# A change to a kernel

A Trainium2 kernel in raw Bass. Each change is traced through the code before it is run; then its result is given, and at the end why.

## The inputs

From the reference program:

~~~python
kernel_name = 'mk_perceiver_d2_seqx_r4_8350c2'
~~~

The reference program's inputs, by name, type and shape:

~~~text
x: float32 [32, 32, 256]
ctx_1024: float32 [32, 257, 256]
itok_BxS_8_8191: int32 [32, 32]
itok_BxS2_1_8191: int32 [32, 257]
mask_BxSxS2_if1: int32 [32, 32, 257]
L0_xattn_W_q: float32 [256, 256]
L0_xattn_W_k: float32 [256, 256]
L0_xattn_W_v: float32 [256, 256]
L0_xattn_W_o: float32 [256, 256]
L0_attn_w_qkv: float32 [256, 768]
L0_attn_b_qkv: float32 [768]
L0_attn_w_out: float32 [256, 256]
L0_attn_b_out: float32 [256]
L0_ffn_w_gate: float32 [768, 256]
L0_ffn_w_up: float32 [768, 256]
L0_ffn_w_down: float32 [256, 768]
L1_xattn_edge_index: int32 [2, 16]
L1_xattn_Wq: float32 [256, 256]
L1_xattn_bq: float32 [256]
L1_xattn_Wk: float32 [256, 256]
L1_xattn_bk: float32 [256]
L1_xattn_Wv: float32 [256, 256]
L1_xattn_bv: float32 [256]
L1_attn_lt_w_in: float32 [768, 256]
L1_attn_lt_b_in: float32 [768]
L1_attn_lt_w_out: float32 [256, 256]
L1_attn_lt_b_out: float32 [256]
L1_attn_st_w_in: float32 [768, 256]
L1_attn_st_b_in: float32 [768]
L1_attn_st_w_out: float32 [256, 256]
L1_attn_st_b_out: float32 [256]
L1_attn_protos: float32 [8, 256]
L1_attn_fus_w: float32 [256, 512]
L1_attn_fus_b: float32 [256]
L1_ffn_router_weight: float32 [256, 8]
L1_ffn_w1: float32 [8, 256, 704]
L1_ffn_w2: float32 [8, 352, 256]
~~~

## The kernel

This version passes the check below. Parts that the changes do not touch are left out, as marked.

~~~python
from contextlib import ExitStack
import math
import numpy as np
import concourse.bass as bass
from concourse import mybir
F32 = mybir.dt.float32
I32 = mybir.dt.int32
I16 = mybir.dt.int16
BF16 = mybir.dt.bfloat16
ALU = mybir.AluOpType
ACT = mybir.ActivationFunctionType
AX = mybir.AxisListType
NB, SQ, D, SK = 32, 32, 256, 257
NH, DH = 16, 16
P = 128
NT = NB * SQ // P
BT = P // SQ
KT = D // P
NG = NH // 4
FF = 768
FT = FF // P
QB = 32
NE, FE = 8, 352
FCH = [(0, 128), (128, 128), (256, 96)]
T_ALL = NT * P
MB = (2 * T_ALL - NE) // P + NE
XR = D + NE
ROUND = 1.5 * 2.0 ** 23
BIG = 3e38
FAR = 2.0 ** 16
LN_EPS = 1e-5
# ... lines 32 to 43 left out
def at_least(eng, sem, value):
    if isinstance(value, int) and value <= 0:
        return
    eng.wait_ge(sem, value)
# ... lines 48 to 53 left out
        self.start, self.per, self.first = self.base + self.n, per, first
# ... lines 55 to 64 left out
    def link(self, eng, ins):
        eng.wait_ge(self.sem, self.done(ins))
class Uses:
    def __init__(self, order):
        self.index, self.first = {}, {}
# ... lines 70 to 76 left out
    def __init__(self, tensor, at=0):
        self.tensor, self.at = tensor, at
# ... lines 79 to 83 left out
        piece = self.tensor[0:shape[0], self.at:self.at + held]
# ... lines 85 to 91 left out
def build(nc, a, out):
    with ExitStack() as ctx:
        def sb(name, shape, dt=F32, where=ctx):
            return where.enter_context(nc.sbuf_tensor(name, shape, dt))
        def sem(name):
            return ctx.enter_context(nc.semaphore(name))
        psum = ctx.enter_context(nc.psum_tensor("psum", [P, 8, 512], F32))
        bank = [psum[:, i, :] for i in range(8)]
# ... lines 100 to 144 left out
        ratio, cx, segment, tiles, first_own, second_own = [], [], [], [], [], []
# ... lines 146 to 161 left out
        self.last = cst[0:16, C_LAST:C_LAST + 16]
        self.half = cst[:, C_HALF:C_HALF + 16]
# ... lines 164 to 182 left out
        self.below = cst[:, E_BELOW:E_BELOW + P]
# ... lines 184 to 202 left out
def distance_attention(nc, block, a, sb_, own_sems, given_back, gone, sem, ratio_sem, psum, bank, c, cst, x, w, loaded, x_loaded, wn, late, early):
    with ExitStack() as own:
        def sb(name, shape, dt=F32):
            return sb_(name, shape, dt, own)
        PER = NBLK // (BT * (NT - 2))
        N = NT * BT
        round_by = sb("round_by", [P, 1])
# ... lines 210 to 218 left out
        bias = [sb(f"bias{i}", [P, NG, SK]) for i in range(2)]
# ... lines 220 to 222 left out
        prob = [sb(f"prob{i}", [P, NG, SK]) for i in range(2)]
        mx, negm = sb("mx", [P, BT, NG]), sb("negm", [P, BT, NG])
        esum, rden = [sb(f"esum{i}", [P, BT, NG]) for i in range(2)], sb("rden", [P, BT, NG])
        pT = [sb(f"pT{i}", [P, NG, 2, P]) for i in range(2)]
# ... lines 227 to 230 left out
        oT, xn, xT = sb("oT", [P, KT, P]), sb("xn", [P, D]), sb("xT", [P, KT, P])
        stat, mv, rstd = sb("stat", [P, 6]), sb("mv", [P, 2]), sb("rstd", [P, 1])
        veps = sb("veps", [P, 1])
# ... lines 234 to 239 left out
        st = Steps(sem("xa_dve_steps"))
# ... lines 241 to 246 left out
        negm_ready, p_ready = sem("negm_ready"), sem("p_ready")
        pt_full, pt_done = sem("pt_full"), [sem("pt0_done"), sem("pt1_done")]
        pv_done, keys_read = sem("pv_done"), sem("keys_read")
        var_ready, rstd_ready, xn_ready = sem("var_ready"), sem("rstd_ready"), sem("xn_ready")
# ... lines 251 to 264 left out
        ratio = RatioAttention(nc, lambda name, shape: (late if name[0:-1] in IN_LATE else early).take(shape),
                               lambda name: ratio_sem("ra_" + name), psum, bank, c, x, w, loaded)
# ... lines 267 to 293 left out
        def _(act):
# ... lines 295 to 310 left out
            def exps(n, g):
# ... lines 312 to 319 left out
                nc.scalar.activation(prob[n % 2][:, g, :], s_sb[n % 2][:, g, :], ACT.Exp,
                                     bias=negm[:, b, g:g + 1], accum_out=esum[t % 2][:, b, g:g + 1]) \
# ... lines 322 to 514 left out
        def _(dve):
# ... lines 516 to 519 left out
            def norm(t):
                dve.wait_ge(rstd_ready, t + 1)
                at_least(dve, misc_full, uses["xT", t - 1] if t > 0 else 0)
                nc.vector.tensor_scalar(xn[:], x[:, t, :], mv[:, 0:1], rstd[:], ALU.subtract, ALU.mult) \
                    .then_inc(xn_ready, 1)
# ... lines 525 to 552 left out
            def copy_turned(n):
# ... lines 554 to 558 left out
                dve.wait_ge(p_ready, 4 * n + 4)
# ... lines 560 to 564 left out
            def denominators(t):
                dve.wait_ge(p_ready, 4 * BT * (t + 1))
# ... lines 567 to 572 left out
            def own_heads_of(t):
# ... lines 574 to 576 left out
                src = oo[:].rearrange("p (n h q) -> p n h q", n=BT * KT, h=2)
# ... lines 578 to 656 left out
        def _(pool):
            nc.gpsimd.memset(round_by[:], ROUND).then_inc(round_set, 1)
            pool.wait_ge(round_set, 1)
            pool.wait_ge(cst_loaded, 16)
            def root(t):
                pool.wait_ge(var_ready, t + 1)
                nc.gpsimd.tensor_tensor(rstd[:], veps[:], c.half[:, 0:1], ALU.pow).then_inc(rstd_ready, 1)
# ... lines 664 to 708 left out
        ins = nc.tensor.transpose(dst[:, P * k:P * k + P], src[:, P * k:P * k + P], c.ident)
# ... lines 710 to 719 left out
        ins = nc.tensor.matmul(dst[:, 0:D], lhs_T[:, k, :], weight[:, k, :], start=(k == 0), stop=(k == n - 1))
    return ins
def spread_heads(eng, kbd, kT, head):
    src = kT[:].rearrange("p (b k) -> p b k", b=BT)
# ... lines 724 to 756 left out
def turn_blocks(nc, pT, prob):
    return nc.vector.transpose(pT[:].rearrange("p n q -> p (n q)"), prob[:].rearrange("p n k -> p (n k)"))
# ... lines 759 to 762 left out
        own, at = slice(SQ * h, SQ * h + SQ), DH * (h % 2)
        ins = nc.vector.tensor_tensor(
            o[own, :].rearrange("p (b i d) -> p i b d", b=BT, i=NG),
            shares(src)[own, :, :, at:at + DH],
            rden[own, :].rearrange("p (i b) -> p i b", b=BT).unsqueeze(3).broadcast_to([SQ, NG, BT, DH]), ALU.mult)
# ... lines 768 to 785 left out
class RatioAttention:
    def __init__(self, nc, sb, sem, psum, bank, c, x, w, loaded):
        xn, xT = [sb(f"xn{i}", [P, D]) for i in range(2)], [sb(f"xT{i}", [P, KT, P]) for i in range(3)]
        stat, mv = sb("stat", [P, 6]), [sb(f"mv{i}", [P, 2]) for i in range(2)]
        veps, rstd = [sb(f"veps{i}", [P, 1]) for i in range(2)], [sb(f"rstd{i}", [P, 1]) for i in range(2)]
# ... lines 791 to 795 left out
        square, inverse, num, prob, pT = ([sb(f"{name}{i}", [P, NH, SQ]) for i in range(2)]
# ... lines 797 to 799 left out
        s_banks, x_bank, qk_bank, v_bank, o_banks, y_bank = psum[:, 0:2, :], *bank[4:7], psum[:, 2:4, :], bank[7]
        eps, below = sb("eps", [P, 1]), [sb(f"below{i}", [P, 1]) for i in range(2)]
        st = Steps(sem("dve_steps"))
        below_ready = sem("below_ready")
        each_token = sb("each_token", [P, P])
        consts_set, marked, row_full, row_ready = sem("consts_set"), sem("marked"), sem("row_full"), sem("row_ready")
        var_ready, rstd_ready, xn_ready = sem("var_ready"), sem("rstd_ready"), sem("xn_ready")
# ... lines 807 to 811 left out
        sub_ready, p_ready, pT_ready = sem("sub_ready"), sem("p_ready"), sem("pT_ready")
        o_full, o_read, o_ready, oT_ready = sem("o_full"), sem("o_read"), sem("o_ready"), sem("oT_ready")
        y_full, y_done = sem("y_full"), sem("y_done")
# ... lines 815 to 817 left out
        def root(pool, n):
            pool.wait_ge(var_ready, n + 1)
            nc.gpsimd.tensor_tensor(rstd[n % 2][:], veps[n % 2][:], c.half[:, 0:1], ALU.pow).then_inc(rstd_ready, 1)
        def shift(pool, n):
            pool.wait_ge(rstd_ready, n + 1)
            nc.gpsimd.tensor_scalar(below[n % 2][:], mv[n % 2][:, 0:1], rstd[n % 2][:], -1.0, ALU.mult, ALU.mult) \
                .then_inc(below_ready, 1)
# ... lines 825 to 829 left out
        def pool_step(pool, u):
# ... lines 831 to 833 left out
            if there(u):
                pool.wait_ge(v_done, u + 1)
                at_least(pool, o_full, u - 1)
# ... lines 837 to 844 left out
            if there(u + 1):
                n = u + 1
                pool.wait_ge(s_read, n + 1)
                at_least(pool, p_ready, n - 1)
                for i, half in enumerate(HALVES):
                    pool.wait_ge(inverse_ready, 2 * n + i + 1)
                    nc.gpsimd.tensor_tensor(num[n % 2][:, half, :], square[n % 2][:, half, :],
                                            inverse[n % 2][:, half, :], ALU.mult).then_inc(ratio_ready, 1)
                    pool.wait_ge(ratio_ready, 2 * n + i + 1)
                    nc.gpsimd.tensor_tensor(num[n % 2][:, half, :], num[n % 2][:, half, :],
                                            c.causal.unsqueeze(1).broadcast_to([P, NH // 2, SQ]), ALU.add) \
                        .then_inc(masked_ready, 1)
        def act_own(act, n):
            act.wait_ge(o_full, n + 1)
            at_least(act, o_ready, n)
            nc.scalar.copy(sums[:].rearrange("p (i b) -> p i b", b=BT), shares(o_banks)[:, :, :, 32])
            for h in range(4):
                mine, at = slice(SQ * h, SQ * h + SQ), DH * (h % 2)
# ... lines 863 to 865 left out
        def act_norm(act, n):
            act.wait_ge(below_ready, n - 1)
            act.wait_ge(xn_ready, n)
            at_least(act, xT_full, n - 1)
            nc.scalar.activation(xn[n % 2][:], x[:, n, :], ACT.Identity, bias=below[n % 2][:], scale=rstd[n % 2][:]) \
                .then_inc(xn_ready, 1)
        def act_output(act, n):
            act.wait_ge(y_full, n + 1)
            nc.scalar.copy(x[:, n, :], y_bank[:, 0:D]).then_inc(y_done, 1)
        def act_exp(act, u):
            act.wait_ge(sub_ready, u + 1)
            at_least(act, pT_ready, u - 1)
            nc.scalar.activation(prob[u % 2][:], num[u % 2][:], ACT.Exp).then_inc(p_ready, 1)
        def act_step(act, u):
# ... lines 880 to 890 left out
            if there(u + 2):
# ... lines 892 to 894 left out
                for m in range(KT):
                    at = P * (KT + m)
                    ins = nc.scalar.activation(kT[:, m, :], qk_bank[:, at:at + P], ACT.Identity,
                                               bias=w["ra_bqk"][:, KT + m:KT + m + 1])
                ins.then_inc(k_ready, 1)
                at_least(act, s_full, n - 1)
                for m in range(KT):
                    at = P * m
                    nc.scalar.activation(q2T[n % 2][:, m, :], qk_bank[:, at:at + P], ACT.Square,
                                         bias=w["ra_bqk"][:, m:m + 1])
                    ins = nc.scalar.activation(qm2T[n % 2][:, m, :], qk_bank[:, at:at + P], ACT.Identity,
                                               bias=bq2[:, m:m + 1], scale=-2.0)
# ... lines 907 to 909 left out
            if there(u + 1):
# ... lines 911 to 913 left out
                nc.scalar.activation(in_banks(inverse[n % 2]), s_banks[:, :, D:2 * D], ACT.Identity, bias=eps[:]) \
                    .then_inc(den_ready, 1)
                nc.scalar.activation(in_banks(square[n % 2]), s_banks[:, :, 0:D], ACT.Square, scale=0.5) \
# ... lines 917 to 923 left out
                act_output(act, u - 1)
        def pe_start(pe):
            pe.wait_ge(loaded["ratio"], 16 * len(GROUPS["ratio"]))
            pe.wait_ge(consts_set, 1)
            for k in range(KT):
# ... lines 929 to 939 stand in the diff
                                       stop=(k == KT - 1), skip_group_check=True)
            ins.then_inc(y_full, 1)
        def pe_values(pe, u):
            pe.wait_ge(pT_ready, u + 1)
            pe.wait_ge(vbd_ready, u + 1)
            at_least(pe, o_read, u)
            weigh_values(nc, o_banks, pT[u % 2], vbd[u % 2], c).then_inc(o_full, 1)
        def pe_step(pe, u):
            if there(u + 3):
                n = u + 3
                pe.wait_ge(xn_ready, n + 1)
                at_least(pe, xT_done, n)
                turn_tokens(nc, x_bank, xn[n % 2], c).then_inc(xT_full, 1)
# ... lines 953 to 970 left out
            if there(u - 1):
                pe_output(pe, u - 1)
            if there(u):
                pe_values(pe, u)
        def norm_stats(dve, n):
            i = n % 2
            st.link(dve, nc.vector.bn_stats(stat[:], x[:, n, :]))
            at_least(dve, xn_ready, n - 1)
            st.link(dve, nc.vector.bn_aggr(mv[i][:], stat[:]))
            nc.vector.tensor_scalar(veps[i][:], mv[i][:, 1:2], LN_EPS, None, ALU.add).then_inc(var_ready, 1)
        def norm_apply(dve, n):
            i = n % 2
            dve.wait_ge(rstd_ready, n + 1)
            at_least(dve, xT_full, n - 1)
            nc.vector.tensor_scalar(xn[i][:], x[:, n, :], mv[i][:, 0:1], rstd[i][:], ALU.subtract, ALU.mult) \
                .then_inc(xn_ready, 1)
        def features(dve, n):
            dve.wait_ge(o_read, n + 1)
            st.link(dve, nc.vector.reciprocal(rden[:], sums[:]))
            nc.vector.tensor_tensor(
# ... lines 991 to 993 left out
                ALU.mult).then_inc(o_ready, 1)
            dve.wait_ge(o_ready, n + 1)
            at_least(dve, y_full, n - 1)
            to_features(nc, oT[n % 2], o).then_inc(oT_ready, 1)
        def off_maximum(dve, n):
            here = num[n % 2]
            for i, half in enumerate(HALVES):
                dve.wait_ge(masked_ready, 2 * n + i + 1)
                ins = nc.vector.tensor_reduce(mx[:, half], here[:, half, :], AX.X, ALU.max)
# ... lines 1003 to 1008 stand in the diff
            st.done(nc.vector.memset(each_token[:], 1.0))
            st.done(nc.vector.tensor_copy(wide[:], w["ra_bv"][:].broadcast_to([P, KT, P])))
            st.link(dve, nc.vector.tensor_scalar(bq2[:], w["ra_bqk"][:, 0:KT], -2.0, None, ALU.mult))
            dve.sem_inc(consts_set, 1)
        def dve_row(dve):
            dve.wait_ge(row_full, 1)
            nc.vector.tensor_tensor(row[:], qk_bank[:, 0:D], w["ra_bo"][:], ALU.add).then_inc(row_ready, 1)
        def dve_step(dve, u):
            if there(u - 1):
                features(dve, u - 1)
            if there(u):
                off_maximum(dve, u)
# ... lines 1021 to 1029 stand in the diff
                for half in HALVES:
                    nc.vector.reciprocal(inverse[n % 2][:, half, :], inverse[n % 2][:, half, :]) \
                        .then_inc(inverse_ready, 1)
        self.root, self.norm_stats, self.norm_apply = root, norm_stats, norm_apply
        self.pool_start, self.pe_start, self.dve_start, self.dve_row = pool_start, pe_start, dve_start, dve_row
# ... lines 1035 to 1057 stand in the diff
    unit, raw, squashed = sb("unit", [P, 1]), sb("raw", [P, 1]), sb("squashed", [P, 1])
# ... lines 1059 to 1064 stand in the diff
    act_steps = Steps(fsem("act_steps"))
    wt_full, wt_done = fsem("wt_full"), fsem("wt_done")
    veps_ready, rstd_ready = fsem("veps_ready"), fsem("rstd_ready")
    top_ready, top_turned = fsem("top_ready"), fsem("top_turned")
# ... lines 1069 to 1078 stand in the diff
    context = ContextAttention(nc, a, lambda name, shape: (wn_left if wn_left.has(shape) else shared).take(shape),
                               lambda name: sem("cx_" + name), bank, c, x, w, loaded, cx, Region(used_up))
    DOWN = [bank[7], bank[6]]
    def integers(piece):
        return piece.bitcast(I16).rearrange("p (n two) -> p n two", two=2)[:, :, 0]
    def piece_of(n):
        n %= 2 * FT
        return n // 2, n % 2
    def turned(copy, n):
        src = RING[n % len(RING)].rearrange("p (j o) -> p j o", j=4)
        if n < 6:
            dst = (w_gate_T, w_up_T)[n // 3]
            return copy(dst[:].rearrange("p k (o q) -> p (k o) q", q=P)[:, 4 * (n % 3):4 * (n % 3) + 4, :], src)
        i = n - 6
        return copy(w_down_T[:].rearrange("p f (o q) -> p (f o) q", q=P)[:, 4 * i:4 * i + 4, :], src)
    @block.sync
    def _(sp):
        sp.wait_ge(given_back, 1)
        sp.wait_ge(ratio.o_full, NT)
# ... lines 1098 to 1102 left out
            sp.dma_start(cx.rows[t][:], a["ctx_tiles"][t]).then_inc(cx.rows_loaded[t], 16)
        sp.wait_ge(wt_full, 9)
        context.rows_load(sp)
        sp.wait_ge(top_ready, O + 1)
        context.tiles_load(sp)
    @block.gpsimd
# ... lines 1109 to 1114 stand in the diff
            nc.gpsimd.tensor_tensor(rstd[:, at], veps[:, at], c.half[:, at], ALU.pow).then_inc(rstd_ready, 1)
        context.pool_start(pool)
        for u in range(-4, NT - 3):
            context.pool(pool, u)
        segment.pool_start(pool)
# ... lines 1120 to 1122 left out
    def _(act):
        def to_integers(piece, i):
            return nc.scalar.activation(piece, piece, ACT.Identity, bias=round_by[:], scale=inv[:, i:i + 1])
        def evict(n):
            act.wait_ge(gu_full, n + 1)
            m, h = piece_of(n)
            dst = (gate, up)[n // (2 * FT)]
            nc.scalar.copy(dst[:, m, 512 * h:512 * h + 512], bank[2 + n % 6][:]).then_inc(gu_done, 1)
        def turned_weights(first, count):
            for n in range(first, first + count):
                act.wait_ge(wt_full, n + 1)
                turned(nc.scalar.copy, n).then_inc(wt_done, 1)
        act.wait_ge(given_back, 1)
        ratio.act_own(act, NT - 2)
        turned_weights(0, 6)
        ratio.act_exp(act, NT - 1)
# ... lines 1139 to 1148 stand in the diff
            src = bank[i % 2][:].rearrange("p (j k t) -> p j k t", j=2, k=KT)
            for j in range(2):
                at = P * (2 * i + j)
                ins = nc.scalar.copy(xT[:, :, at:at + P], src[:, j, :, :])
            ins.then_inc(xT_done, 1)
        nc.scalar.activation(squashed[:], scale[:, X:X + 1], ACT.Sigmoid)
# ... lines 1155 to 1179 stand in the diff
                to_integers(gate[:, m, T // 4 * q:T // 4 * (q + 1)], O).then_inc(o_1, 1)
        for u in range(-3, NT + 1):
            context.act(act, u)
            if u >= NT - 2:
                segment.act(act, u - NT - 1)
    @block.tensor
    def _(pe):
# ... lines 1187 to 1193 left out
        def turn_weights(first, count):
            for n in range(first, first + count):
                at_least(pe, wt_done, n - len(RING) + 1)
                for j in range(4):
                    if n < 6:
                        i = 4 * (n % 3) + j
                        src = wgu[:, n // 3, :].rearrange("p (o k q) -> p k o q", o=FT, k=KT)[:, i // FT, i % FT, :]
                    else:
                        i = 4 * (n - 6) + j
                        src = wgu[:, 2, :].rearrange("p (o f q) -> p f o q", o=KT, f=FT)[:, i // KT, i % KT, :]
                    ins = nc.tensor.transpose(RING[n % len(RING)][:, P * j:P * j + P], src, c.ident)
                ins.then_inc(wt_full, 1)
        pe.wait_ge(given_back, 1)
        for done in (ratio.xT_done, ratio.qk_done, ratio.v_done, ratio.s_read):
            pe.wait_ge(done, NT)
# ... lines 1209 to 1218 stand in the diff
            at_least(pe, xT_done, i - 1)
            for j in range(2):
                ins = turn_tokens(nc, bank[i % 2][:, D * j:D * j + D], xn[:, 2 * i + j, :], c)
            ins.then_inc(xT_full, 1)
        for n in range(4 * FT):
# ... lines 1224 to 1232 left out
            if n == 2 * FT:
                spread_top(G)
        spread_top(U)
        spread_top(H)
# ... lines 1237 to 1241 left out
        spread_top(O)
# ... lines 1243 to 1247 left out
        for t in range(NT):
            at_least(pe, added, t - 1)
            for f in range(FT):
                if t % (NT // 4) == 0:
                    pe.wait_ge(o_ready, FT * (4 * t // NT) + f + 1)
                ins = nc.tensor.matmul(DOWN[t % 2][:, 0:D], gate[:, f, P * t:P * t + P], w_down_T[:, f, :],
                                       start=(f == 0), stop=(f == FT - 1))
            ins.then_inc(y_full, 1)
# ... lines 1256 to 1265 left out
        pe.wait_ge(context.y_done, NT)
    @block.vector
    def _(dve):
        def magnitude(i, n, piece):
            return nc.vector.tensor_reduce(peak[:, i, n:n + 1], piece, AX.XY if len(piece.shape) == 3 else AX.X,
                                           ALU.max, apply_absolute_value=True)
        def top_of(i, n):
            nc.vector.tensor_reduce(top[:, i:i + 1], peak[:, i, 0:n], AX.X, ALU.max).then_inc(top_ready, 1)
        def most_of(i):
            dve.wait_ge(top_turned, i + 1)
            nc.vector.tensor_reduce(most[0:1, i:i + 1], turned_top, AX.X, ALU.max).then_inc(most_ready, 1)
        def set_scale(i, by):
            dve.wait_ge(topall_full, i + 1)
            st.link(dve, nc.vector.tensor_scalar(scale[:, i:i + 1], topall, by, 1e-12, ALU.mult, ALU.max))
        def scales(i, unit_of=None):
            if unit_of is None:
                set_scale(i, 1.0 / 32767.0)
                nc.vector.reciprocal(inv[:, i:i + 1], scale[:, i:i + 1]).then_inc(scale_set[i], 1)
            else:
                set_scale(i, share[:, i:i + 1])
                st.link(dve, nc.vector.reciprocal(raw[:], scale[:, i:i + 1]))
                nc.vector.tensor_tensor(inv[:, i:i + 1], raw[:], unit_of, ALU.mult).then_inc(scale_set[i], 1)
        def stats_of(first, last):
            for t in range(first, last):
                ins = nc.vector.bn_stats(stats[:, t, :], x[:, t, :])
            st.link(dve, ins)
        def variance(i, first, last):
# ... lines 1293 to 1328 stand in the diff
            dve.wait_ge(gu_done, n + 1)
            m, h = piece_of(n)
            ins = magnitude(G, n, gate[:, m, 512 * h:512 * h + 512])
        st.link(dve, ins)
        top_of(G, 2 * FT)
# ... lines 1334 to 1355 stand in the diff
                st.link(dve, largest_up(FT - 1))
                top_of(U, FT)
        st.link(dve, ins)
        top_of(H, FT)
# ... lines 1360 to 1373 stand in the diff
        most_of(O)
        scales(O, unit[:])
        context.dve_consts(dve)
        segment.dve_row(dve)
        def rounded(q):
            for m in range(FT):
                dve.wait_ge(o_1, FT * q + m + 1)
                piece = gate[:, m, T // 4 * q:T // 4 * (q + 1)]
                nc.vector.tensor_scalar(piece, piece, ROUND, scale[:, O:O + 1], ALU.subtract, ALU.mult) \
                    .then_inc(o_ready, 1)
        def add(t):
            dve.wait_ge(y_full, t + 1)
# ... lines 1386 to 1407 left out
        for u in range(1, NT + 1):
# ... lines 1409 to 1412 left out
            if u in (3, 4):
                dve.wait_ge(context.y_done, u - 2)
# ... lines 1415 to 1420 left out
class ContextAttention:
    def __init__(self, nc, a, sb, sem, bank, c, x, w, loaded, cx, far_from):
        SCALE = D ** -0.5
        xn, xT = [sb(f"xn{i}", [P, D]) for i in range(2)], [sb(f"xT{i}", [P, KT, P]) for i in range(2)]
        stat, mv = sb("stat", [P, 6]), [sb(f"mv{i}", [P, 2]) for i in range(2)]
        veps, rstd = [sb(f"veps{i}", [P, 1]) for i in range(2)], [sb(f"rstd{i}", [P, 1]) for i in range(2)]
        far = [far_from.take([P, BT, KT, SK]) for i in range(2)], [far_from.take([P, BT, 2, D]) for i in range(2)]
        ctxT, rows = cx.turned + far[0], cx.rows + far[1]
        last = sb("last", [P, NT, D])
# ... lines 1430 to 1433 left out
        prob, esum = [sb(f"prob{i}", [P, SK]) for i in range(2)], [sb(f"esum{i}", [P, 1]) for i in range(2)]
        rden = [sb(f"rden{i}", [P, 1]) for i in range(2)]
        pT, mix, mixT = sb("pT", [P, 2, P]), sb("mix", [P, D]), sb("mixT", [P, KT, P])
        x_bank, k_bank, s_bank, p_bank, a_bank, m_bank, y_bank, c_bank = bank[0:8]
        st = Steps(sem("dve_steps"))
        consts_set, fold_full, fold_done, consts_done = (sem("consts_set"), sem("fold_full"), sem("fold_done"),
# ... lines 1440 to 1442 left out
        var_ready, rstd_ready, xn_ready = sem("var_ready"), sem("rstd_ready"), sem("xn_ready")
# ... lines 1444 to 1446 left out
        m_full, m_done, y_full, y_done = sem("m_full"), sem("m_done"), sem("y_full"), sem("y_done")
        bias_added = sem("bias_added")
        def rows_load(sp):
            for n in range(NT):
                sp.dma_start(last[:, n, :], a["ctx_rows"][n].unsqueeze(1).broadcast_to([BT, SQ, D])) \
# ... lines 1452 to 1462 left out
        def pool_step(pool, u):
            if there(u + 4):
                n = u + 4
                pool.wait_ge(var_ready, n + 1)
                nc.gpsimd.tensor_tensor(rstd[n % 2][:], veps[n % 2][:], c.half[:, 0:1], ALU.pow) \
                    .then_inc(rstd_ready, 1)
            if there(u + 3):
                n = u + 3
                pool.wait_ge(xn_ready, n + 1)
# ... lines 1472 to 1476 left out
        def act_step(act, u):
# ... lines 1478 to 1482 left out
            if there(u):
                act.wait_ge(nb_ready, u + 1)
                at_least(act, mix_ready, u - 1)
                nc.scalar.activation(prob[u % 2][:], s_bank[:, 0:SK], ACT.Exp, bias=nb[u % 2][:], scale=SCALE,
                                     accum_out=esum[u % 2][:]).then_inc(e_ready, 1)
            if there(u - 1):
                n = u - 1
                act.wait_ge(m_full, n + 1)
                at_least(act, y_full, n)
                nc.scalar.copy(mixT[:], m_bank[:, 0:D].rearrange("p (k t) -> p k t", k=KT)).then_inc(m_done, 1)
            if there(u + 2):
# ... lines 1494 to 1497 left out
                for m in range(KT):
                    nc.scalar.activation(qk[n % 2][:, m, :], k_bank[:, P * m:P * m + P], ACT.Identity,
                                         bias=column[:, m:m + 1])
                nc.scalar.activation(qb[n % 2][:], k_bank[:, D:D + 1], ACT.Identity, bias=offset[:], scale=SCALE) \
                    .then_inc(k_done, 1)
            if there(u):
                act.wait_ge(p_full, u + 1)
                at_least(act, a_full, u)
                nc.scalar.copy(pT[:], p_bank[:, 0:2 * P].rearrange("p (i t) -> p i t", i=2)).then_inc(p_done, 1)
        def pe_start(pe):
# ... lines 1508 to 1514 left out
            pe.wait_ge(consts_set, 1)
            first = True
            for i, (left, right) in enumerate(((w["cx_k"], w["cx_bq"]), (w["cx_q"], w["cx_bk"]))):
                for m in range(KT):
                    for k in range(KT):
                        nc.tensor.matmul(y_bank[:, KT * i + m:KT * i + m + 1], left[:, k, P * m:P * m + P],
                                         right[:, k:k + 1], start=first, stop=True, skip_group_check=True)
                        first = False
# ... lines 1523 to 1526 left out
        def pe_step(pe, u):
            if there(u + 3):
                n = u + 3
                pe.wait_ge(xn_ready, n + 1)
                at_least(pe, xT_done, n)
                turn_tokens(nc, x_bank, xn[n % 2], c).then_inc(xT_full, 1)
# ... lines 1533 to 1567 left out
            if there(u - 1):
# ... lines 1569 to 1571 left out
                project_tokens(nc, y_bank, mixT, w["cx_v"]).then_inc(y_full, 1)
# ... lines 1573 to 1582 left out
        def norm_stats(dve, n):
# ... lines 1584 to 1587 left out
            nc.vector.tensor_scalar(veps[i][:], mv[i][:, 1:2], LN_EPS, None, ALU.add).then_inc(var_ready, 1)
        def norm_apply(dve, n):
            i = n % 2
            dve.wait_ge(rstd_ready, n + 1)
            at_least(dve, xT_full, n - 1)
            nc.vector.tensor_scalar(xn[i][:], x[:, n, :], mv[i][:, 0:1], rstd[i][:], ALU.subtract, ALU.mult) \
                .then_inc(xn_ready, 1)
        def dve_start(dve):
            dve.wait_ge(loaded["cross"], 16 * len(GROUPS["cross"]))
            nc.vector.tensor_copy(bias_wide[:], w["cx_bq"][:].unsqueeze(2).broadcast_to([P, KT, P])) \
                .then_inc(consts_set, 1)
# ... lines 1599 to 1604 left out
        def dve_step(dve, u):
            if there(u + 1):
# ... lines 1607 to 1613 left out
                nc.vector.tensor_tensor(nb[i][:], qb[i][:], mx[:], ALU.subtract).then_inc(nb_ready, 1)
            if there(u - 1):
                n = u - 1
                dve.wait_ge(y_full, n + 1)
                dve.wait_ge(bias_added, n + 1)
                nc.vector.scalar_tensor_tensor(x[:, n, :], y_bank[:, 0:D], rden[n % 2][:], x[:, n, :], ALU.mult,
                                               ALU.add).then_inc(y_done, 1)
# ... lines 1621 to 1633 left out
        self.fold_done, self.consts_done, self.y_full = fold_done, consts_done, y_full
        self.y_done = y_done
class SegmentAttention:
    def __init__(self, nc, in_wn, in_shared, sem, psum, bank, c, x, w, loaded):
# ... lines 1638 to 1640 left out
        def sb(name, shape):
            return (in_wn if name in IN_WN or name[0:-1] in IN_WN else in_shared).take(shape)
        column, xT = in_shared.take([P, KT]), in_shared.take([P, NT, KT, P])
        self.turned, self.kept_end = xT, in_shared.at
        U = 2 * NT
        kinds = ("lt", "st")
        xn = [sb(f"xn{i}", [P, D]) for i in range(2)]
        stat, mv = sb("stat", [P, 6]), [sb(f"mv{i}", [P, 2]) for i in range(2)]
        veps, rstd = [sb(f"veps{i}", [P, 1]) for i in range(2)], [sb(f"rstd{i}", [P, 1]) for i in range(2)]
# ... lines 1650 to 1652 left out
        score, prob = [sb(f"score{i}", [P, NH, SQ]) for i in range(2)], [sb(f"prob{i}", [P, NH, SQ]) for i in range(2)]
        pT, mx = [sb(f"pT{i}", [P, NH, SQ]) for i in range(2)], sb("mx", [P, NH])
# ... lines 1655 to 1657 left out
        lmax, first, chosen = sb("lmax", [P, 1]), sb("first", [P, NE]), sb("chosen", [P, 1])
# ... lines 1659 to 1662 left out
        f_bank, v_bank, y_bank = bank[0], bank[1], bank[4]
# ... lines 1664 to 1667 left out
        y_part, others_part = y_bank[:, 0:D], y_bank[:, D:D + P]
        st = Steps(sem("dve_steps"))
        var_ready, rstd_ready, xn_ready = sem("var_ready"), sem("rstd_ready"), sem("xn_ready")
        consts_set, marked = sem("consts_set"), sem("marked")
# ... lines 1672 to 1674 left out
        y_full, y_ready, short_ready = sem("y_full"), sem("y_ready"), sem("short_ready")
# ... lines 1676 to 1678 left out
        p_ready, pT_ready = sem("p_ready"), sem("pT_ready")
        o_full, o_read, o_ready, oT_ready = sem("o_full"), sem("o_read"), sem("o_ready"), sem("oT_ready")
# ... lines 1681 to 1696 left out
        def root(pool, t):
            pool.wait_ge(var_ready, t + 1)
            nc.gpsimd.tensor_tensor(rstd[t % 2][:], veps[t % 2][:], c.half[:, 0:1], ALU.pow) \
                .then_inc(rstd_ready, 1)
# ... lines 1701 to 1708 left out
        def pool_step(pool, u):
# ... lines 1710 to 1718 left out
            if s == 1 and there(t + 1):
                pool.wait_ge(xn_ready, t + 2)
# ... lines 1721 to 1731 left out
        def act_own(act, n):
            act.wait_ge(o_full, n + 1)
# ... lines 1734 to 1740 left out
        def act_exp(act, n):
            act.wait_ge(sub_ready, n + 1)
            at_least(act, pT_ready, n - 1)
            nc.scalar.activation(prob[n % 2][:], score[n % 2][:], ACT.Exp).then_inc(p_ready, 1)
        def act_y(act, t):
            act.wait_ge(y_full, t + 1)
            at_least(act, short_ready, t)
            for m in range(KT):
                ins = nc.scalar.activation(yT[:, m, :], y_part[:, P * m:P * m + P], ACT.Identity,
                                           bias=column[:, m:m + 1])
# ... lines 1751 to 1754 left out
        def act_step(act, u):
# ... lines 1756 to 1762 left out
            if there(u + 2, U):
                n = u + 2
                bias = w[kinds[s] + "_bqk"]
                act.wait_ge(qk_full, n + 1)
                at_least(act, kbd_ready, n)
                for m in range(KT):
                    at = P * (KT + m)
                    ins = nc.scalar.activation(kT[:, m, :], qk_bank[:, at:at + P], ACT.Identity,
                                               bias=bias[:, KT + m:KT + m + 1])
                ins.then_inc(k_ready, 1)
                at_least(act, s_full, n - 1)
                for m in range(KT):
                    ins = nc.scalar.activation(qT[n % 2][:, m, :], qk_bank[:, P * m:P * m + P], ACT.Identity,
                                               bias=bias[:, m:m + 1])
# ... lines 1777 to 1912 left out
        def off_maximum(dve, n):
# ... lines 1914 to 1937 left out
        def turn(dve, n):
            dve.wait_ge(p_ready, n + 1)
            at_least(dve, o_full, n - 1)
            turn_blocks(nc, pT[n % 2], prob[n % 2]).then_inc(pT_ready, 1)
# ... lines 1942 to 1994 left out
        self.features, self.off_maximum, self.dve_turn, self.short, self.add = features, off_maximum, turn, short, add
# ... lines 1996 to 2032 left out
def experts(nc, block, a, sb_, region, sem, bank, c, x, w, loaded, segment, ex, given_back, out):
    if True:
        def sb(name, shape, dt=F32):
            return region.take(shape, dt)
# ... lines 2037 to 2042 left out
        RING = 4
        stats, mv = kept("stats", [P, NT, 6]), kept("mv", [P, NT, 2])
        veps, rstd = kept("veps", [P, NT]), kept("rstd", [P, NT])
        xn, xT = kept("xn", [P, NT, D]), segment.turned
        logit, raw, prob = sb("logit", [P, NT, NE]), sb("raw", [P, NT, NE]), sb("prob", [P, NT, NE])
        rest, tie, hot = sb("rest", [P, NT, NE]), sb("tie", [P, NT, NE]), sb("hot", [P, 2, NT, NE])
        both, most, which = sb("both", [P, NT, NE], BF16), sb("most", [P, NT]), sb("which", [P, NT])
        most_rest, sum_ready = sb("most_rest", [P, NT]), esem("sum_ready")
        route = sb("route", [P, NT, NE])
        below, ones = kept("below", [P, P], BF16), kept("ones", [P, P], BF16)
        iota, k_exact = kept("iota", [P, P], BF16), esem("counts_ready")
        nearly, n_blocks = sb("nearly", [P, NE]), sb("n_blocks", [P, NE])
        earlier, first = sb("earlier", [P, NE, NE]), sb("first", [P, NE])
# ... lines 2056 to 2063 left out
        last, after = sb("last", [P, NE]), sb("after", [P, MB, NE])
# ... lines 2065 to 2072 left out
        y_bank, rT_bank, gT_bank, o_bank = bank[0:2], bank[2:4], bank[4:6], bank[6:8]
        logits, ranks, told_bank = bank[1][:, 0:NT * NE], bank[6][:, 0:(NT + 1) * NE], bank[4][:, 0:2 * MB]
        st = Steps(esem("dve_steps"))
# ... lines 2076 to 2078 left out
        veps_ready, rstd_ready, xn_ready = esem("veps_ready"), esem("rstd_ready"), esem("xn_ready")
# ... lines 2080 to 2088 left out
        weight_ready, o_full, o_ready = esem("weight_ready"), esem("o_full"), esem("o_ready")
# ... lines 2090 to 2477 left out
    ratio = 2.0 ** (-8.0 / NH)
# ... lines 2479 to 2562 left out
~~~

## The check

Each version is built for the chip and then run in the instruction-level simulator with its race detector on. The run must end, and the outputs must be finite and agree with the reference within bounds. A version can fail by a data race, a semaphore race, a deadlock, NaN or inf, wrong values, a read of memory that it has not written, or a refusal by the build. The simulator fills memory that was never written with NaN and refuses most reads of bytes that still belong to an earlier tile. The race detector takes semaphore waits and drains, with what follows from them, as order. Queue order serves between TensorE's matmuls and transposes, except in the row-tile case below; on another engine it does not order a compute instruction's write after an earlier compute instruction's read, whatever the distance. It also counts as data races, when nothing orders them, two engines on one PSUM bank and 32-partition quadrant, reads included; two matmuls from different row tiles of one tiling mode into one bank and quadrant; and two Pool instructions in which different Q7 cores both read or both write the same 16 partitions, the cores being counted from each operand's start partition. A wait on an engine's compute instruction covers its earlier compute instructions. Most reads of SBUF or PSUM bytes last written under another tensor's name are refused, padding included.

## Change 1, to the kernel above

~~~diff
--- before.py
+++ after.py
@@ -929,11 +929,15 @@
                 ins = nc.tensor.matmul(qk_bank[:, 0:D], wide[:, k, :], w["ra_o"][:, k, :], start=(k == 0),
                                        stop=(k == KT - 1))
             ins.then_inc(row_full, 1)
-        def pe_output(pe, n):
+        def pe_residual(pe, n):
             at_least(pe, y_done, n)
             pe.wait_ge(row_ready, 1)
             nc.tensor.matmul(y_bank[:, 0:D], c.ident, x[:, n, :], start=True, stop=False, skip_group_check=True)
             nc.tensor.matmul(y_bank[:, 0:D], each_token[0:1, :], row[0:1, :], start=False, stop=False, skip_group_check=True)
+        def pe_output(pe, n):
+            pe_residual(pe, n)
+            pe_features(pe, n)
+        def pe_features(pe, n):
             pe.wait_ge(oT_ready, n + 1)
             for k in range(KT):
                 ins = nc.tensor.matmul(y_bank[:, 0:D], oT[n % 2][:, k, :], w["ra_o"][:, k, :], start=False,
@@ -1003,6 +1007,10 @@
             st.link(dve, ins)
             nc.vector.tensor_tensor(here[:], here[:], mx[:].unsqueeze(2).broadcast_to(flat), ALU.subtract) \
                 .then_inc(sub_ready, 1)
+        def turn(dve, n):
+            dve.wait_ge(p_ready, n + 1)
+            at_least(dve, o_full, n - 1)
+            turn_blocks(nc, pT[n % 2], prob[n % 2]).then_inc(pT_ready, 1)
         def dve_start(dve):
             dve.wait_ge(loaded["ratio"], 16 * len(GROUPS["ratio"]))
             st.done(nc.vector.memset(eps[:], 1e-6))
@@ -1021,9 +1029,7 @@
             if there(u + 5):
                 norm_stats(dve, u + 5)
             if there(u):
-                dve.wait_ge(p_ready, u + 1)
-                at_least(dve, o_full, u - 1)
-                turn_blocks(nc, pT[u % 2], prob[u % 2]).then_inc(pT_ready, 1)
+                turn(dve, u)
             if there(u + 1):
                 n = u + 1
                 dve.wait_ge(den_ready, n + 1)
@@ -1035,23 +1041,26 @@
         self.pool, self.act, self.pe, self.dve = pool_step, act_step, pe_step, dve_step
         self.act_own, self.act_exp, self.pe_output, self.pe_values = act_own, act_exp, pe_output, pe_values
         self.dve_features, self.act_output = features, act_output
+        self.dve_off_maximum, self.dve_turn = off_maximum, turn
         self.xT_done, self.qk_done, self.v_done, self.s_read, self.o_full = xT_done, qk_done, v_done, s_read, o_full
-        self.y_done = y_done
+        self.y_done, self.y_full, self.y_part = y_done, y_full, y_bank[:, 0:D]
+        self.pe_residual, self.pe_features = pe_residual, pe_features
 def quantised_ffn(nc, block, given_back, a, sb_, sem, bank, c, x, w, loaded, wn, cx, ratio, shared, segment):
     def sb(name, shape, dt=F32):
         return sb_("ff_" + name, shape, dt)
     def fsem(name):
         return sem("ff_" + name)
     T = NT * P
+    FIRST, BY_ACT = NT - 1, 6
     stats, mv = sb("stats", [P, NT, 6]), sb("mv", [P, NT, 2])
-    veps, rstd = sb("veps", [P, NT]), sb("rstd", [P, NT])
+    veps, rstd, below = sb("veps", [P, NT]), sb("rstd", [P, NT]), sb("below", [P, BY_ACT])
     xn, xT = sb("xn", [P, NT, D]), shared.take([P, KT, T])
     gate, used_up = shared.take([P, FT, T]), sb("used_up", [P, FT * T + 2 * KT * FF])
     mostly_dead = Region(used_up)
     up = mostly_dead.take([P, FT, T])
-    FIRST = NT - 2
     RING = [bank[i] for i in (4, 5, 6, 0, 1)]
     sig = xn[:].rearrange("p (i t) d -> p i (t d)", i=2)
+    TOKEN_HALVES = (slice(0, T // 2), slice(T // 2, T))
     X, G, U, H, O = range(5)
     peak, top, most = sb("peak", [P, 5, 2 * FT]), sb("top", [P, 5]), sb("most", [1, 5])
     scale, inv, share = sb("scale", [P, 5]), sb("inv", [P, 5]), sb("share", [P, 5])
@@ -1059,6 +1068,8 @@
     w_gate_T, w_up_T = mostly_dead.take([P, KT, FF]), mostly_dead.take([P, KT, FF])
     w_down_T = sb("w_down_T", [P, FT, D])
     round_by, ones = sb("round_by", [P, 1]), sb("ones", [P, P])
+    raise_by, clip_at, minus = sb("raise_by", [P, 1]), sb("clip_at", [P, 1]), sb("minus", [P, 1])
+    LARGEST = 65535.0 / 65536.0
     turned_top, topall = bank[0][0:1, 0:P], bank[0][:, P:P + 1]
     wn_left = Region(wn[:].rearrange("p n q -> p (n q)"), segment.kept)
     st = Steps(fsem("dve_steps"))
@@ -1069,10 +1080,11 @@
     most_ready, topall_full = fsem("most_ready"), fsem("topall_full")
     x_normed, x_1, xn_ready, xT_full, xT_done = (fsem("x_normed"), fsem("x_1"), fsem("xn_ready"), fsem("xT_full"),
                                                  fsem("xT_done"))
+    below_ready, minus_set = fsem("below_ready"), fsem("minus_set")
     gu_full, gu_done = fsem("gu_full"), fsem("gu_done")
     scale_set = [fsem(f"scale_set{i}") for i in range(5)]
     consts_set, gate_1, sig_ready, up_1 = fsem("consts_set"), fsem("gate_1"), fsem("sig_ready"), fsem("up_1")
-    sig_used, h_1, o_1, o_ready, y_full = (fsem("sig_used"), fsem("h_1"), fsem("o_1"), fsem("o_ready"),
+    h_made, h_1, o_1, o_ready, y_full = (fsem("h_made"), fsem("h_1"), fsem("o_1"), fsem("o_ready"),
                                              fsem("y_full"))
     added = fsem("added")
     shared.at = max(shared.at, segment.ahead)
@@ -1109,6 +1121,8 @@
     def _(pool):
         nc.gpsimd.memset(round_by[:], ROUND).then_inc(consts_set, 1)
         nc.gpsimd.memset(ones[:], 1.0).then_inc(consts_set, 1)
+        nc.gpsimd.memset(raise_by[:], 192.0).then_inc(consts_set, 1)
+        nc.gpsimd.memset(clip_at[:], 192.0 + LARGEST).then_inc(consts_set, 1)
         ratio.pool(pool, NT - 1)
         for i, at in enumerate((slice(0, FIRST), slice(FIRST, NT))):
             pool.wait_ge(veps_ready, i + 1)
@@ -1139,10 +1153,14 @@
         ratio.act_output(act, NT - 2)
         ratio.act_own(act, NT - 1)
         turned_weights(6, 3)
+        act.wait_ge(below_ready, 1)
+        for t in range(BY_ACT):
+            nc.scalar.activation(xn[:, t, :], x[:, t, :], ACT.Identity, bias=below[:, t:t + 1],
+                                 scale=rstd[:, t:t + 1]).then_inc(x_normed, 1)
         ratio.act_output(act, NT - 1)
-        act.wait_ge(consts_set, 2)
+        act.wait_ge(consts_set, 4)
         act.wait_ge(scale_set[X], 1)
-        for i in range(NT // 2):
+        for i in (1, 3):
             to_integers(xn[:, 2 * i:2 * i + 2, :], X).then_inc(x_1, 1)
         for i in range(NT // 2):
             act.wait_ge(xT_full, i + 1)
@@ -1155,25 +1173,37 @@
         for n in range(2 * FT + 1):
             evict(n)
         act.wait_ge(scale_set[G], 1)
-        for m in range(FT):
+        def squash(m, at):
+            return nc.scalar.activation(sig[:, m % 2, at], integers(gate[:, m, at]), ACT.Sigmoid, scale=scale[:, G:G + 1])
+        for i, half in enumerate(TOKEN_HALVES):
+            act.wait_ge(gate_1, i + 1)
+            squash(0, half).then_inc(sig_ready, 1)
+        evict(2 * FT + 1)
+        for m in range(1, FT):
             act_steps.link(act, to_integers(gate[:, m, :], G))
-            at_least(act, sig_used, m - 1)
-            nc.scalar.activation(sig[:, m % 2, :], integers(gate[:, m, :]), ACT.Sigmoid, scale=scale[:, G:G + 1]) \
-                .then_inc(sig_ready, 1)
-            if m > 0:
-                evict(2 * FT + 2 * m)
+            at_least(act, h_made, m - 1)
+            if m < FT - 1:
+                squash(m, slice(0, T)).then_inc(sig_ready, 1)
+            else:
+                act_steps.link(act, squash(m, slice(0, T)))
+            evict(2 * FT + 2 * m)
             evict(2 * FT + 2 * m + 1)
+        last_sig = sig[:, (FT - 1) % 2, :]
+        act_steps.link(act, nc.scalar.activation(last_sig, last_sig, ACT.Identity, bias=raise_by[:]))
+        nc.scalar.activation(last_sig, last_sig, ACT.Relu, bias=clip_at[:], scale=-1.0).then_inc(sig_ready, 1)
         act.wait_ge(scale_set[U], 1)
         for m in range(2):
             to_integers(up[:, m, :], U).then_inc(up_1, 1)
         act.wait_ge(scale_set[H], 1)
-        for m in range(FT):
+        for m in range(1, FT - 1):
             to_integers(gate[:, m, :], H).then_inc(h_1, 1)
-            if m + 2 < FT:
-                to_integers(up[:, m + 2, :], U).then_inc(up_1, 1)
+            to_integers(up[:, m + 1, :], U).then_inc(up_1, 1)
             if m == FT - 3:
                 context.act_start(act)
                 segment.act_start(act)
+        act.wait_ge(minus_set, 1)
+        nc.scalar.activation(gate[:, FT - 1, :], gate[:, FT - 1, :], ACT.Identity, bias=round_by[:], scale=minus[:]) \
+            .then_inc(h_1, 1)
         act.wait_ge(scale_set[O], 1)
         for q in range(4):
             for m in range(FT):
@@ -1209,10 +1239,11 @@
         turn_weights(0, 6)
         ratio.pe_output(pe, NT - 2)
         ratio.pe_values(pe, NT - 1)
+        ratio.pe_residual(pe, NT - 1)
         turn_weights(6, 3)
-        ratio.pe_output(pe, NT - 1)
+        ratio.pe_features(pe, NT - 1)
         pe.wait_ge(wt_done, 9)
-        pe.wait_ge(consts_set, 2)
+        pe.wait_ge(consts_set, 4)
         spread_top(X)
         for i in range(NT // 2):
             pe.wait_ge(xn_ready, i + 1)
@@ -1293,36 +1324,46 @@
             for t in range(first, last):
                 ins = nc.vector.bn_aggr(mv[:, t, :], stats[:, t, :])
             st.link(dve, ins)
-            nc.vector.tensor_scalar(veps[:, first:last], mv[:, first:last, 1], LN_EPS, None, ALU.add) \
-                .then_inc(veps_ready, 1)
-        def normed(i, first, last):
-            dve.wait_ge(rstd_ready, i + 1)
-            for t in range(first, last):
-                ins = nc.vector.tensor_scalar(xn[:, t, :], x[:, t, :], mv[:, t, 0:1], rstd[:, t:t + 1],
-                                              ALU.subtract, ALU.mult)
-            st.link(dve, ins)
+            nc.vector.tensor_scalar(veps[:, first:last], mv[:, first:last, 1], LN_EPS, None, ALU.add)                 .then_inc(veps_ready, 1)
+        def normed(t, src):
+            return nc.vector.tensor_scalar(xn[:, t, :], src, mv[:, t, 0:1], rstd[:, t:t + 1], ALU.subtract, ALU.mult)
+        def to_integers(piece, i):
+            return nc.vector.tensor_scalar(piece, piece, inv[:, i:i + 1], ROUND, ALU.mult, ALU.add)
         dve.wait_ge(given_back, 1)
-        ratio.dve(dve, NT - 1)
+        ratio.dve_features(dve, NT - 2)
+        ratio.dve_off_maximum(dve, NT - 1)
+        dve.wait_ge(ratio.y_done, 2)
+        stats_of(0, 2)
+        ratio.dve_turn(dve, NT - 1)
         dve.wait_ge(ratio.y_done, FIRST)
-        stats_of(0, FIRST)
+        stats_of(2, FIRST)
         variance(0, 0, FIRST)
         ratio.dve_features(dve, NT - 1)
-        normed(0, 0, FIRST)
-        dve.wait_ge(ratio.y_done, NT)
-        stats_of(FIRST, NT)
+        dve.wait_ge(rstd_ready, 1)
+        nc.vector.scalar_tensor_tensor(below[:], mv[:, 0:BY_ACT, 0], -1.0, rstd[:, 0:BY_ACT], ALU.mult, ALU.mult)             .then_inc(below_ready, 1)
+        for t in range(BY_ACT, FIRST):
+            ins = normed(t, x[:, t, :])
+        st.link(dve, ins)
+        dve.wait_ge(ratio.y_full, NT)
+        st.link(dve, nc.vector.bn_stats(stats[:, FIRST, :], ratio.y_part))
         variance(1, FIRST, NT)
-        magnitude(X, 0, xn[:, 0:FIRST, :])
-        normed(1, FIRST, NT)
-        st.link(dve, magnitude(X, 1, xn[:, FIRST:NT, :]))
+        dve.wait_ge(x_normed, 4)
+        magnitude(X, 0, xn[:, 0:4, :])
+        dve.wait_ge(rstd_ready, 2)
+        st.link(dve, normed(FIRST, ratio.y_part))
+        dve.wait_ge(x_normed, BY_ACT)
+        st.link(dve, magnitude(X, 1, xn[:, 4:NT, :]))
         top_of(X, 2)
         most_of(X)
         scales(X)
         dve.wait_ge(scale_set[X], 1)
         for i in range(NT // 2):
-            dve.wait_ge(x_1, i + 1)
             piece = xn[:, 2 * i:2 * i + 2, :]
-            nc.vector.tensor_scalar(piece, piece, ROUND, scale[:, X:X + 1], ALU.subtract, ALU.mult) \
-                .then_inc(xn_ready, 1)
+            if i % 2 == 0:
+                st.link(dve, to_integers(piece, X))
+            else:
+                dve.wait_ge(x_1, i // 2 + 1)
+            nc.vector.tensor_scalar(piece, piece, ROUND, scale[:, X:X + 1], ALU.subtract, ALU.mult)                 .then_inc(xn_ready, 1)
         context.dve_start(dve)
         segment.dve_start(dve)
         for n in range(2 * FT):
@@ -1334,22 +1375,35 @@
         most_of(G)
         scales(G)
         dve.wait_ge(scale_set[G], 1)
+        for half in TOKEN_HALVES:
+            to_integers(gate[:, 0, half], G).then_inc(gate_1, 1)
         st.link(dve, nc.vector.tensor_scalar(share[:, H:H + 1], scale[:, G:G + 1], 1.0 / 32767.0, None, ALU.mult))
         def largest_up(m):
             dve.wait_ge(gu_done, 2 * FT + 2 * m + 2)
             return magnitude(U, m, up[:, m, :])
+        def rounded_sig(m, at):
+            return nc.vector.tensor_scalar(sig[:, m % 2, at], sig[:, m % 2, at], 192.0, 192.0, ALU.add, ALU.subtract)
         for m in range(FT):
-            dve.wait_ge(sig_ready, m + 1)
-            st.link(dve, nc.vector.tensor_scalar(sig[:, m % 2, :], sig[:, m % 2, :], 192.0, 192.0, ALU.add, ALU.subtract))
-            if m == FT - 1:
+            least = (ALU.min, ALU.subtract)[m == FT - 1]
+            if m == 0:
+                for i, half in enumerate(TOKEN_HALVES):
+                    dve.wait_ge(sig_ready, i + 1)
+                    ins = rounded_sig(0, half)
+                st.link(dve, ins)
+            elif m < FT - 1:
+                dve.wait_ge(sig_ready, m + 2)
+                st.link(dve, rounded_sig(m, slice(0, T)))
+            else:
                 most_of(U)
-            st.link(dve, nc.vector.scalar_tensor_tensor(gate[:, m, :], sig[:, m % 2, :], 65535.0 / 65536.0,
-                                                        integers(gate[:, m, :]), ALU.min, ALU.mult))
+                dve.wait_ge(sig_ready, m + 2)
+            if m == 0:
+                dve.wait_ge(gate_1, 2)
+            nc.vector.scalar_tensor_tensor(gate[:, m, :], sig[:, m % 2, :], LARGEST, integers(gate[:, m, :]), least,
+                                           ALU.mult).then_inc(h_made, 1)
+            dve.wait_ge(h_made, m + 1)
             if m == FT - 1:
                 scales(U)
             ins = magnitude(H, m, gate[:, m, :])
-            if m + 2 < FT:
-                ins.then_inc(sig_used, 1)
             if m < FT - 1:
                 ins = largest_up(m)
             if m == FT - 2:
@@ -1360,14 +1414,17 @@
         most_of(H)
         scales(H, scale[:, G:G + 1])
         dve.wait_ge(scale_set[H], 1)
-        dve.wait_ge(scale_set[U], 1)
-        st.link(dve, nc.vector.tensor_tensor(unit[:], scale[:, H:H + 1], scale[:, U:U + 1], ALU.mult))
-        st.link(dve, nc.vector.tensor_scalar(share[:, O:O + 1], unit[:], 1.0 / 32767.0, None, ALU.mult))
+        st.link(dve, to_integers(gate[:, 0, :], H))
         for m in range(FT):
-            dve.wait_ge(h_1, m + 1)
+            at_least(dve, h_1, m)
             dve.wait_ge(up_1, m + 1)
             st.link(dve, nc.vector.tensor_tensor(gate[:, m, :], integers(gate[:, m, :]), integers(up[:, m, :]),
                                                  ALU.mult))
+            if m == 0:
+                nc.vector.tensor_scalar(minus[:], inv[:, H:H + 1], -1.0, None, ALU.mult).then_inc(minus_set, 1)
+                dve.wait_ge(scale_set[U], 1)
+                st.link(dve, nc.vector.tensor_tensor(unit[:], scale[:, H:H + 1], scale[:, U:U + 1], ALU.mult))
+                st.link(dve, nc.vector.tensor_scalar(share[:, O:O + 1], unit[:], 1.0 / 32767.0, None, ALU.mult))
             ins = magnitude(O, m, gate[:, m, :])
         st.link(dve, ins)
         top_of(O, FT)
~~~

### Trace

1. Hunks in order.
- 929: `pe_output` is split into `pe_residual` and `pe_features`; `y_bank` = bank[7], `y_done`, `row_ready`, `oT_ready`, `y_full`.
- 1003, 1021: `turn` is factored out of `dve_step`.
- 1035: exports `y_full` and `y_part = y_bank[:, 0:D]`; `FIRST` = 7, `BY_ACT` = 6, new `below` [P, 6], `TOKEN_HALVES`.
- 1059, 1069: `raise_by`, `clip_at`, `minus`; semaphores `below_ready`, `minus_set`; `h_made` replaces `sig_used`.
- 1109: two more Pool memsets on `consts_set`.
- 1139: ScalarE normalises tiles 0..5 (`x_normed`), waits `consts_set` 4, rounds pairs 1 and 3 only.
- 1155: chunk 0 squashed by halves (`gate_1`); last chunk clipped on ScalarE; H rounding for m = 1..4, and m = 5 through `minus`.
- 1209: `pe_residual(7)` moves ahead of `turn_weights(6, 3)`; `consts_set` 4.
- 1293: VectorE statistics reordered; tile 7 read from `y_part` in PSUM; VectorE rounds pairs 0 and 2.
- 1334, 1360: gate loop with `h_made`; VectorE rounds chunk 0 for G and H; writes `minus`.

2. Constants: NT = 32·32/128 = 8, KT = 2, FT = 6, T = 1024. New SBUF is 6 + 3 floats per partition, too small to sum.

3. Split of `pe_output`. `pe_residual(7)` begins with `at_least(pe, y_done, 7)`, so the ScalarE copy of tile 6 out of bank 7 is complete. The transposes between the two halves write `RING[6 % 5]`, `RING[7 % 5]`, `RING[8 % 5]` = banks 5, 6, 0. The Trainium skill, "PSUM — Partial Sum Buffer", states that the written-bits are cleared only over the bank holding the output, so the open group in bank 7 keeps its bits. Deadlock? `y_done` 7 comes from `act_output(act, 6)`, which needs `y_full` 7 from `pe_output(pe, 6)`, earlier on the TensorE queue. No cycle.

4. Dropping `ratio.dve(dve, 7)`. At u = 7 the printed step does `features(6)`, `off_maximum(7)` and `turn(7)`; u+1 and u+5 are beyond NT. All three are called again by name. `stats_of(0, 2)` follows `y_done` 2. `stats_of(2, 7)` follows `y_done` 7, which traces back to `oT_ready` 7 from `features(6)`, already issued. Closed.

5. New readers of bank 7 for tile 7. TensorE ends the group with `ins.then_inc(y_full, 1)`, value 8. Two engines are released by that value.
- ScalarE: `act.wait_ge(y_full, n + 1)` with n = 7, then `nc.scalar.copy(x[:, n, :], y_bank[:, 0:D]).then_inc(y_done, 1)`, raising `y_done` to 8. It reads bank 7, columns 0:256, 128 partitions.
- VectorE: `dve.wait_ge(ratio.y_full, NT)`, then `nc.vector.bn_stats(stats[:, FIRST, :], ratio.y_part)`, and later `normed(FIRST, ratio.y_part)`. Same bank, same columns, all four quadrants.
The removed block held `dve.wait_ge(ratio.y_done, NT)` and read `x` in SBUF instead.

6. Does anything order the ScalarE copy before `bn_stats`? The VectorE waits ahead of it in the phase are `given_back`, the waits inside `features` (`o_read` 8, `o_ready`, `y_full` 6), `y_done` 2 and 7, `p_ready` 8, `rstd_ready` 1, its own steps and `y_full` 8. `y_done` 7 is the copy of tile 6. `o_read` 8 belongs to `act_own(act, 7)`, which stands before `act_output(act, 7)` on the ScalarE queue, so it covers only earlier instructions. `y_full` 8 is TensorE's, and the copy itself depends on it. No wait reaches the copy.

7. Does anything order `bn_stats` before the copy? ScalarE waits, ahead of the copy, on `wt_full`, `below_ready` 1 and `y_full` 8. `below_ready` is incremented by the `scalar_tensor_tensor` into `below`, which VectorE issues before `dve.wait_ge(ratio.y_full, NT)`; it says nothing about `bn_stats`. The next ScalarE wait on VectorE is `scale_set[X]`, after the copy. This direction is open too.

8. The second VectorE read, `normed(7, y_part)`, follows `x_normed` 4 and `rstd_ready` 2. `x_normed` counts the activations placed before the copy, so even its final value 6 precedes it. `rstd_ready` 2 comes from Pool through `veps_ready` 2 from VectorE. Also unordered against the copy. The check counts two engines on one PSUM bank and quadrant as a data race, reads included, and the Trainium skill, "PSUM — Partial Sum Buffer", reports ScalarE-read with VectorE-read colliding on the chip. Finding: an unordered pair on bank 7, twice over.

9. The rest of the norm. `below` = mean·(−1)·rstd is read by ScalarE after `below_ready`; that increment follows `rstd_ready` 1 and `y_done` 7, so `rstd[:, 0:6]` and `x[:, 0:6]` are covered. `range(6, 7)` has one trip, so `ins` is defined. `magnitude(X, 0, xn[:, 0:4])` follows `x_normed` 4. `magnitude(X, 1, xn[:, 4:8])` follows `x_normed` 6 and the links for tiles 6 and 7. `normed` takes one PSUM tensor input with pointer scalars, which is a legal form. `x_1`: ScalarE gives 1 for i = 1 and 2 for i = 3, and `i // 2 + 1` gives 1 and 2. `consts_set` has four increments and both waits ask for 4.

10. Gate loop counts. `sig_ready`: 1 and 2 for the halves of m = 0, then 3..6 for m = 1..4, and 7 from the Relu. VectorE waits m + 2: 3 at m = 1, 5 at m = 3, 7 at m = 5. Evictions: 0..12, 13, then 14/15 up to 22/23, 24 in all. `squash(2)` overwrites `sig[:, 0]` after `h_made` 1; `squash(5)` after `h_made` 4, the product for m = 3. The write of `gate[:, 0]` follows `sig_ready` 2 and `gate_1` 2. `most_of(U)` at m = 5 needs `largest_up(5)`, `gu_done` 24, from evictions that ScalarE issues before the Relu and after `h_made` 4, which VectorE has posted. No cycle.

11. Values of the last chunk. With r the sigmoid rounded by +192, Relu(192 + L − (192 + r)) = max(L − r, 0). The spacing of fp32 at 192 is 2^-16, so `clip_at` is exact. Subtracting L gives −min(r, L), so `gate[:, 5]` holds −h. The magnitude is absolute, and `minus` = −`inv[H]` restores the sign in the rounding. Consistent.

12. H stage. `h_1`: m = 1..4 give 1..4, the `minus` activation gives 5; `at_least(dve, h_1, m)` matches, with m = 0 linked on VectorE. `up_1`: chunks 0, 1, then 2..5, six in order. `minus_set` is posted at m = 0, needing only `up_1` 1. The bodies of `context.act_start` and `segment.act_start` are left out.

13. Weighing. Counts, operand forms and values close in steps 3, 4 and 9 to 12. The fault of steps 5 to 8 stands on printed lines: ScalarE's copy of tile 7 and VectorE's two reads of `ratio.y_part` touch bank 7 with no semaphore path in either direction, on every schedule, and ahead of the gate phase. The version is expected to build and then fail with a data race, a PSUM bank conflict on bank 7.

Verdict before the run: it fails with a data race (chance of passing: 4 in 100).

### Result

The version failed with a data race.

~~~text
PsumBankConflict: PSUM bank conflict (core 0): Activation READ(psum) and the earlier DVE READ(psum) both use PSUM bank 7, partitions 0-31, and nothing orders them: the earlier instruction is DVE instruction #658 and engine Activation is only synchronized with DVE instructions through #656.
Prior Instruction I-7159 : DVE BNStats wait:S[ra_y_full]>=8 out=[dt.float32@ff_stats_set+42:[[48, 128], [1, 6]]] in=[dt.float32@psum_set+3584:[[4096, 128], [1, 256]]]  update:S[ff_dve_steps]++1
Current Instruction I-6086 : ACT TensorCopy wait:S[ra_y_full]>=8 out=[dt.float32@x_set+1792:[[2048, 128], [1, 256]]] in=[dt.float32@psum_set+3584:[[4096, 128], [1, 256]]]  update:S[ra_y_done]++1
~~~

## Trying a fix

Steps 5 to 8 found this fault. I-7159 (DVE #658) is `bn_stats` on `ratio.y_part`, I-6086 is `act_output(act, NT - 1)`; both wait only for `ra_y_full` 8, and Activation knows DVE only through #656. The copy must be ordered against `normed(FIRST, ratio.y_part)` too; behind the wait for `scale_set[X]` it follows that read as well.

~~~diff
--- before.py
+++ after.py
@@ -1158,7 +1158,7 @@
             nc.scalar.activation(xn[:, t, :], x[:, t, :], ACT.Identity, bias=below[:, t:t + 1],
                                  scale=rstd[:, t:t + 1]).then_inc(x_normed, 1)
-        ratio.act_output(act, NT - 1)
         act.wait_ge(consts_set, 4)
         act.wait_ge(scale_set[X], 1)
+        ratio.act_output(act, NT - 1)
         for i in (1, 3):
             to_integers(xn[:, 2 * i:2 * i + 2, :], X).then_inc(x_1, 1)
~~~

`scale_set[X]` comes after both VectorE reads of bank 7, so the copy is ordered behind them. Its printed producers need `x_normed` 6, the turned weights and Pool constants, not `y_done` 8, so no cycle shows. The copy precedes both `x_1` increments, so `xn_ready` 2 covers it before bank 7 is reused and `x` is added to. A left-out wait for `y_done` 8, or a hidden second fault, remains possible. Chance of passing: 87 in 100.

The patched version passed the check.

The pass confirms that a copy placed after `act.wait_ge(scale_set[X], 1)` follows both VectorE reads of bank 7, and that no deadlock results; the patched version was not run on a chip. The patch cures the fault and keeps both PSUM reads, but orders more than needed: the copy can no longer overlap the peak exchange and scale computation. A count posted by `normed(FIRST, ratio.y_part)` would suffice.

## Why change 1 failed

The deciding rule is the check's: two engines on one PSUM bank and quadrant need a semaphore order, reads included. In the passing kernel VectorE waited `dve.wait_ge(ratio.y_done, NT)` and read `x` in SBUF, so the copy was the only reader of this result in bank 7.

A chip would be harmed when the reads overlap, by the page that step 8 names: an error, and wrong data for the readers (not run for this kernel).

The trace in hindsight. Steps 5 to 7 decided it: both readers of bank 7 hang on `y_full` 8, and `below_ready` is posted before `bn_stats`. Two lists of waits are incomplete. Step 6 leaves out `masked_ready` 15 and 16 in `off_maximum` and `o_full` 6 in `turn`, which come from Pool and TensorE work that does not depend on the copy. Step 7 leaves out ScalarE's earlier waits in `act_exp` and `act_own`, among them `sub_ready`, `pT_ready` and `o_ready`, which VectorE posts before `below`.

The second pair of step 8, `normed` on `y_part`, was not reported by the failing run. The patched version keeps that read and puts the copy behind it as well. It also keeps the code of steps 3, 4 and 9 to 12 except for the place of the copy, which supports those counts and the sign argument in the simulator. Step 6 assigned `o_read` to `act_own`, whose increment is in left-out lines. Step 12 left the `act_start` bodies open.

To carry over. When a change lets one engine read a matmul result straight from PSUM while another engine still copies that bank out, check for a semaphore path between the two readers. Both waiting on the same TensorE count does not order them.
